# Finish phase: low-half weight splits, the second-bias add and the start-up order of ScalarE redistributed over GpSimd, VectorE and ScalarE

A Trainium2 kernel in raw Bass, reviewed for correctness before it was run.

## The reference

~~~python
import numpy as np
import jax
import jax.numpy as jnp
def _softmax(x, axis=-1):
    return jax.nn.softmax(x, axis=axis)
def _gelu(x):
    return jax.nn.gelu(x, approximate=True)
def _silu(x):
    return jax.nn.silu(x)
def _sigmoid(x):
    return jax.nn.sigmoid(x)
def _layernorm(x, axis=-1, eps=1e-05):
    m = jnp.mean(x, axis=axis, keepdims=True)
    v = jnp.var(x, axis=axis, keepdims=True)
    return (x - m) / jnp.sqrt(v + eps)
def _scatter_add(tgt, idx, src, axis=0):
    return tgt.at[idx].add(src)
def _segment_sum(src, seg, n):
    return jax.ops.segment_sum(src, seg, n)
kernel_name = 'mk_gnn_resnorm_d1_gnn_r8_e66906'
def setup_inputs(seed: int=0):
    np.random.seed(seed)
    _w = jnp.asarray
    def _rec_inputs():
        import jax
        import jax.numpy as jnp
        _gk = jax.random.key(seed)
        x = -6.415e-05 + 1 * jax.random.normal(jax.random.fold_in(_gk, 1), (2500, 512), jnp.float32)
        src = jax.random.randint(jax.random.fold_in(_gk, 2), (40000,), 0, 2500, jnp.int32)
        dst = jax.random.randint(jax.random.fold_in(_gk, 3), (40000,), 0, 2500, jnp.int32)
        _o = jnp.argsort(dst, stable=True)
        src = src[_o]
        dst = dst[_o]
        edge_type_10 = jax.random.randint(jax.random.fold_in(_gk, 12), (40000,), 0, 10, jnp.int32)
        edge_weight = 0.000747931 + 0.998196 * jax.random.normal(jax.random.fold_in(_gk, 13), (40000,), jnp.float32)
        return (x, src, dst, edge_type_10, edge_weight)
    x, src, dst, edge_type_10, edge_weight = _rec_inputs()
    def _L0_gnn_setup():
        import jax, jax.numpy as jnp
        import numpy as np
        N, E, H, D, C, L = (2500, 40000, 8, 64, 512, 2)
        def layer_norm(x, g, b, eps=1e-05):
            mu = x.mean(-1, keepdims=True)
            var = ((x - mu) ** 2).mean(-1, keepdims=True)
            return (x - mu) / jnp.sqrt(var + eps) * g + b
        key = jax.random.key(seed)
        ks = jax.random.split(key, 14)
        s = 0.02
        x = jax.random.normal(ks[0], (N, C), jnp.float32)
        edge_index = jax.random.randint(ks[1], (2, E), 0, N, jnp.int32)
        edge_type = jax.random.randint(ks[2], (E,), 0, 10, jnp.int32)
        edge_repre = jax.random.normal(ks[3], (E,), jnp.float32)
        Wq = jax.random.normal(ks[4], (L, C, C), jnp.float32) * s
        Wk = jax.random.normal(ks[5], (L, C, C), jnp.float32) * s
        Wv = jax.random.normal(ks[6], (L, C, C), jnp.float32) * s
        Ws = jax.random.normal(ks[7], (L, C, C), jnp.float32) * s
        bq = jnp.zeros((L, C), jnp.float32)
        bk = jnp.zeros((L, C), jnp.float32)
        bv = jnp.zeros((L, C), jnp.float32)
        bs = jnp.zeros((L, C), jnp.float32)
        W1 = jax.random.normal(ks[8], (C, 2 * C), jnp.float32) * s
        b1 = jnp.zeros((2 * C,), jnp.float32)
        W2 = jax.random.normal(ks[9], (2 * C, C), jnp.float32) * s
        b2 = jnp.zeros((C,), jnp.float32)
        ln_g = jnp.ones((C,), jnp.float32)
        ln_b = jnp.zeros((C,), jnp.float32)
        return {'x': x, 'edge_index': edge_index, 'edge_type': edge_type, 'edge_repre': edge_repre, 'Wq': Wq, 'bq': bq, 'Wk': Wk, 'bk': bk, 'Wv': Wv, 'bv': bv, 'Ws': Ws, 'bs': bs, 'W1': W1, 'b1': b1, 'W2': W2, 'b2': b2, 'ln_g': ln_g, 'ln_b': ln_b}
    _L0_gnn_all = _L0_gnn_setup()
    _L0_gnn_in = {k: v for k, v in _L0_gnn_all.items() if k in ('Wq', 'bq', 'Wk', 'bk', 'Wv', 'bv', 'Ws', 'bs', 'W1', 'b1', 'W2', 'b2', 'ln_g', 'ln_b')}
    del _L0_gnn_all
    return {'x': x, 'src': src, 'dst': dst, 'edge_type_10': edge_type_10, 'edge_weight': edge_weight, 'L0_gnn_Wq': _L0_gnn_in['Wq'], 'L0_gnn_bq': _L0_gnn_in['bq'], 'L0_gnn_Wk': _L0_gnn_in['Wk'], 'L0_gnn_bk': _L0_gnn_in['bk'], 'L0_gnn_Wv': _L0_gnn_in['Wv'], 'L0_gnn_bv': _L0_gnn_in['bv'], 'L0_gnn_Ws': _L0_gnn_in['Ws'], 'L0_gnn_bs': _L0_gnn_in['bs'], 'L0_gnn_W1': _L0_gnn_in['W1'], 'L0_gnn_b1': _L0_gnn_in['b1'], 'L0_gnn_W2': _L0_gnn_in['W2'], 'L0_gnn_b2': _L0_gnn_in['b2'], 'L0_gnn_ln_g': _L0_gnn_in['ln_g'], 'L0_gnn_ln_b': _L0_gnn_in['ln_b']}
def reference(x, src, dst, edge_type_10, edge_weight, L0_gnn_Wq, L0_gnn_bq, L0_gnn_Wk, L0_gnn_bk, L0_gnn_Wv, L0_gnn_bv, L0_gnn_Ws, L0_gnn_bs, L0_gnn_W1, L0_gnn_b1, L0_gnn_W2, L0_gnn_b2, L0_gnn_ln_g, L0_gnn_ln_b):
    import jax
    import jax.numpy as jnp
    def _L0_gnn_ref(x, edge_index, edge_type, edge_repre, Wq, bq, Wk, bk, Wv, bv, Ws, bs, W1, b1, W2, b2, ln_g, ln_b):
        import jax, jax.numpy as jnp
        import numpy as np
        N, E, H, D, C, L = (2500, 40000, 8, 64, 512, 2)
        def layer_norm(x, g, b, eps=1e-05):
            mu = x.mean(-1, keepdims=True)
            var = ((x - mu) ** 2).mean(-1, keepdims=True)
            return (x - mu) / jnp.sqrt(var + eps) * g + b
        src, dst = (edge_index[0], edge_index[1])
        enc = x
        scale = 1.0 / jnp.sqrt(jnp.float32(D))
        for l in range(L):
            q = (x @ Wq[l] + bq[l]).reshape(N, H, D)
            k = (x @ Wk[l] + bk[l]).reshape(N, H, D)
            v = (x @ Wv[l] + bv[l]).reshape(N, H, D)
            a = (q[dst] * k[src]).sum(-1) * scale
            amax = jax.ops.segment_max(a, dst, num_segments=N)
            amax = jnp.where(jnp.isfinite(amax), amax, 0.0)
            e = jnp.exp(a - amax[dst])
            denom = jax.ops.segment_sum(e, dst, num_segments=N)
            alpha = e / (denom[dst] + 1e-16)
            agg = jax.ops.segment_sum(alpha[:, :, None] * v[src], dst, num_segments=N).reshape(N, C)
            x = agg + (x @ Ws[l] + bs[l]) + enc
        x = layer_norm(x, ln_g, ln_b)
        x = jax.nn.relu(x @ W1 + b1) @ W2 + b2 + x
        x = layer_norm(x, ln_g, ln_b)
        return x + enc
    edge_index = jnp.stack([src, dst])
    x = _layernorm(x + _L0_gnn_ref(x, edge_index, edge_type_10, edge_weight, L0_gnn_Wq, L0_gnn_bq, L0_gnn_Wk, L0_gnn_bk, L0_gnn_Wv, L0_gnn_bv, L0_gnn_Ws, L0_gnn_bs, L0_gnn_W1, L0_gnn_b1, L0_gnn_W2, L0_gnn_b2, L0_gnn_ln_g, L0_gnn_ln_b), axis=-1)
    return x
_drawn_inputs = setup_inputs
def setup_inputs(seed=0):
    import zlib
    import numpy as np
    out = dict(_drawn_inputs(seed))
    spreads = {'L0_gnn_bq': (0.0, 0.8),
     'L0_gnn_bk': (0.0, 0.8),
     'L0_gnn_bv': (0.0, 0.1),
     'L0_gnn_bs': (0.0, 0.1),
     'L0_gnn_b1': (0.0, 0.542),
     'L0_gnn_b2': (0.0, 0.1),
     'L0_gnn_ln_g': (1.0, 0.2),
     'L0_gnn_ln_b': (0.0, 0.1)}
    factors = {'L0_gnn_Wq': 5.039, 'L0_gnn_Wk': 4.929}
    for name, (base, spread) in spreads.items():
        noise = np.random.default_rng([zlib.crc32(name.encode()), seed]).standard_normal(out[name].shape)
        drawn = base * np.exp(spread * noise) if base else spread * noise
        out[name] = jnp.asarray(drawn.astype(out[name].dtype))
    for name, factor in factors.items():
        out[name] = (out[name] * factor).astype(out[name].dtype)
    return out
~~~

## The kernel before

This version passed the check below.

Parts that the change does not touch are left out, as marked.

~~~python
import concourse.bass as bass
from concourse import mybir
from contextlib import ExitStack
F32 = mybir.dt.float32
F32R = mybir.dt.float32r
BF16 = mybir.dt.bfloat16
I32 = mybir.dt.int32
ALU = mybir.AluOpType
ACT = mybir.ActivationFunctionType
AX = mybir.AxisListType
P = 128
NODES, EDGES, C, HEADS, LAYERS = 2500, 40000, 512, 8, 2
HID = 2 * C
D = C // HEADS
KC = C // P
FC = HID // P
BLOCKS = -(-NODES // P)
ROWS = BLOCKS * P
TPS = 2
SE = TPS * P
EDGE_ROWS = -(-EDGES // SE)
STEPS = EDGE_ROWS + BLOCKS - 1
TILES = STEPS * TPS
STEP_GROUPS = 2
TABLE = STEP_GROUPS * P
CHUNKS = P // HEADS
CT = TILES // CHUNKS
SLOTS = CT * P
HALF = 8
BODY = 2 * HALF
RING = HALF
PRODS = 4
EVS, SUMS = 4, 2
SIDE_STEPS = [3, 4, 5, 6]
HOT_STEPS, HOTS = 2, 4
Q_PARTS = 3
AGG = C + HEADS
DVE_HEADS1, DVE_HEADS2 = 4, 5
BIG = 1e30
PAD_DST = 1 << 20
EPS = 1e-5
# ... lines 42 to 44 left out
class Phase:
    def __init__(self, nc, stack, tag):
        self.nc, self.stack, self.tag, self.sems = nc, stack, tag, []
    def sb(self, name, shape, dt=F32):
        return self.stack.enter_context(self.nc.sbuf_tensor(f"{self.tag}_{name}", shape, dt))
    def ps(self, name, shape):
        return self.stack.enter_context(self.nc.psum_tensor(f"{self.tag}_{name}", shape, F32))
    def sem(self, name):
        self.sems.append(self.nc.alloc_semaphore(f"{self.tag}_{name}"))
# ... lines 54 to 64 left out
def build_constants(nc, k):
    with ExitStack() as stack:
# ... lines 67 to 70 left out
        with nc.Block() as block:
            @block.gpsimd
            def _(pool):
                nc.gpsimd.iota(row_i[:], pattern=[[1, P]], base=0, channel_multiplier=0).then_inc(iotas_done, 1)
                nc.gpsimd.iota(col_i[:], pattern=[[0, 1]], base=0, channel_multiplier=1).then_inc(iotas_done, 1)
            @block.vector
            def _(dve):
# ... lines 78 to 84 left out
def build_step_tables(nc, k):
    with ExitStack() as stack:
# ... lines 87 to 138 left out
        with nc.Block() as block:
            @block.sync
            def _(sp):
# ... lines 142 to 146 left out
                sp.wait_ge(local_out, 16 * STEP_GROUPS)
            @block.gpsimd
            def _(pool):
                nc.gpsimd.iota(bound_i[:], pattern=[[P, BLOCKS + 1]], base=0,
                               channel_multiplier=0).then_inc(bound_in, 1)
                pool.wait_ge(rows_known, 1)
                for g in range(STEP_GROUPS):
                    at = bass.IndirectOffsetOnAxis(ap=row_i[:, g:g + 1], axis=0)
                    nc.gpsimd.indirect_dma_start(src_i[:, g, :], None, k.src, at).then_inc(src_in, 16)
                    nc.gpsimd.indirect_dma_start(sdst_i[:, g, :], None,
                                                 k.dst.rearrange("(r e) -> r e", e=SE), at).then_inc(sdst_in, 16)
            @block.vector
            def _(dve):
# ... lines 160 to 176 left out
                link(v.tensor_copy(stop_row[:], start_i[:, 0:BLOCKS]))
                link(v.tensor_tensor(n_steps[:], stop_row[:], first_row[:], ALU.subtract))
                link(v.tensor_tensor(passed[:], start[:, 1:], start[:, 0:BLOCKS], ALU.is_gt))
                link(v.tensor_tensor(n_steps[:], n_steps[:], passed[:], ALU.mult))
                link(v.memset(zeros[:], 0.0))
                link(v.tensor_tensor_scan(steps_end[:], n_steps[:], zeros[:], 0.0, ALU.add, ALU.add))
                link(v.tensor_tensor(lead[:], first_row[:], n_steps[:], ALU.add))
                link(v.tensor_tensor(lead[:], lead[:], steps_end[:], ALU.subtract))
                link(v.memset(lead_diff[:], 0.0))
                link(v.tensor_tensor(lead_diff[:, 0:BLOCKS - 1], lead[:, 1:], lead[:, 0:BLOCKS - 1], ALU.subtract))
                for g in range(STEP_GROUPS):
                    link(v.tensor_scalar(step_no[:, g:g + 1], k.iota_col[:], float(g * P), None, ALU.add))
# ... lines 189 to 202 left out
                for g in range(STEP_GROUPS):
                    link(v.tensor_scalar(local[:, g, :], sdst_f[:, g, :], block_lo[:, g:g + 1], None, ALU.subtract))
                link(v.tensor_scalar(inside[:], local[:], 0.0, None, ALU.is_ge))
                link(v.tensor_scalar(inside_hi[:], local[:], float(P), None, ALU.is_lt))
# ... lines 207 to 275 left out
def project(nc, k, layer):
    with ExitStack() as stack:
        ph = Phase(nc, stack, f"proj{layer}")
        OUTS = 2
        whole = lambda t, n: t.rearrange("p (c n) -> p c n", n=n)
        at_edges = k.edge[:].rearrange("p t h -> p (t h)")[:, 0:KC * C]
        at_q = k.q3[:, (BLOCKS - 3) * Q_PARTS * C:].bitcast(F32)[:, 0:KC * C]
        raw = [whole(at_edges, C), whole(at_q, C)]
        w = [[ph.sb(f"w{i}{part}", [P, KC, C], F32R) for part in ("hi", "lo")] for i in range(OUTS)]
        bias = ph.sb("bias", [P, OUTS + 1, C])
        x = ph.sb("x", [P, 2, C])
        enc = ph.sb("enc", [P, 2, C]) if layer else x
        skip = ph.sb("skip", [P, 2, C]) if layer else None
        inv = ph.sb("inv", [P, 2, HEADS]) if layer else None
        xt = ph.sb("xt", [P, 2, 2, KC, P], F32R)
        k_out = ph.sb("k_out", [P, 2, C])
# ... lines 292 to 295 left out
        raw_in = [ph.sem(f"raw_in{i}") for i in range(OUTS)]
        w_hi, w_lo = ph.sem("w_hi"), ph.sem("w_lo")
        bias_in = ph.sem("bias_in")
        enc_in = [ph.sem("enc_in0"), ph.sem("enc_in1")]
        skip_in = [ph.sem("skip_in0"), ph.sem("skip_in1")] if layer else None
        enc_free, skip_free = ph.sem("enc_free"), ph.sem("skip_free")
        x_ready, turned = ph.sem("x_ready"), ph.sem("turned")
# ... lines 303 to 310 left out
        with nc.Block() as block:
            @block.gpsimd
            def _(pool):
                for i, b in enumerate((k.bk, k.bq, k.bs)):
                    pool.dma_start(bias[:, i, :], b[layer].partition_broadcast(P)).then_inc(bias_in, 16)
                pool.wait_ge(bias_in, 16 * (OUTS + 1))
                def skip_base(b, u, it, first):
                    if not first:
                        pool.wait_ge(base_out[u], 16 * it)
                    pool.wait_ge(enc_in[u], 16 * (it + 1))
                    nc.gpsimd.tensor_tensor(base[:, u, :], enc[:, u, :], bias[:, OUTS, :], ALU.add).then_inc(enc_free, 1)
                    pool.wait_ge(enc_free, b + 3)
                    pool.sem_inc(stored_base, 1)
                    pool.dma_start(k.skip_d[layer][bass.ds(b * P, P), :], base[:, u, :]).then_inc(base_out[u], 16)
                def q_leftover(b, u):
                    pool.wait_ge(q_part, 2 * b + 1)
                    nc.gpsimd.tensor_tensor(q_out[:, u, :], q_out[:, u, :], q3_at(b, 0), ALU.subtract).then_inc(q_rest, 1)
                    pool.wait_ge(q_part, 2 * b + 2)
                    nc.gpsimd.tensor_tensor(q3_at(b, 2), q_out[:, u, :], q3_at(b, 1), ALU.subtract).then_inc(q_rest, 1)
                stored_base = ph.sem("stored_base")
                for u in range(2):
# ... lines 332 to 341 left out
            def _(pe):
                def turn(b, u, it):
                    if layer:
                        pe.wait_ge(x_ready, b + 1)
                    else:
                        pe.wait_ge(enc_in[u], 16 * (it + 1))
                    pe.wait_ge(lo_ready, b + 1)
# ... lines 349 to 371 left out
            def _(act):
# ... lines 373 to 391 left out
                for i in range(OUTS):
                    act.wait_ge(raw_in[i], 16)
                    nc.scalar.activation(w[i][0][:], raw[i], ACT.Copy).then_inc(w_hi, 1)
                    if i == 0:
                        high_part(0, 0, 0)
# ... lines 397 to 410 left out
            def _(dve):
# ... lines 412 to 420 left out
                def weight_low(i):
                    dve.wait_ge(w_hi, i + 1)
                    nc.vector.tensor_tensor(w[i][1][:], raw[i], w[i][0][:].bitcast(F32),
                                            ALU.subtract).then_inc(w_lo, 1)
                def assemble(b, u, it):
                    sums = k.work[:, bass.ds(b * AGG, C)]
# ... lines 427 to 439 left out
                def low_part(b, u):
                    dve.wait_ge(hi_ready, b + 1)
                    nc.vector.tensor_tensor(flat_xt(u, 1), xt_ps[u][:], flat_xt(u, 0).bitcast(F32),
                                            ALU.subtract).then_inc(lo_ready, 1)
                def outputs(b, u, it, ahead, beyond):
                    if beyond and layer:
# ... lines 446 to 468 left out
            def _(sp):
                for i, m in enumerate((k.Wk, k.Wq)):
                    sp.dma_start(raw[i], m[layer].rearrange("(c p) n -> p c n", p=P)).then_inc(raw_in[i], 16)
                with sp.Fori(0, BLOCKS // 2) as it:
                    for u in range(2):
# ... lines 474 to 483 left out
        ph.give_back()
def load_split(nc, sp, act, dve, source, raw, parts, raw_in, hi_done, lo_done):
    if sp is not None:
        sp.dma_start(raw, source.rearrange("(c p) n -> p c n", p=P)).then_inc(raw_in, 16)
    if act is not None:
        act.wait_ge(raw_in, 16)
        nc.scalar.activation(parts[0][:], raw, ACT.Copy).then_inc(hi_done, 1)
    if dve is not None:
        dve.wait_ge(hi_done, 1)
        nc.vector.tensor_tensor(parts[1][:], raw, parts[0][:].bitcast(F32), ALU.subtract).then_inc(lo_done, 1)
def side_product(nc, out, xt, w, c, done):
    for n, (a, b) in enumerate(((0, 0), (0, 1), (1, 0))):
# ... lines 496 to 498 left out
def gather_rows(nc, k, pool, table, rows, index, index_ready, asked, rows_used):
    sources = k.src_t[:].rearrange("p s t -> p (s t)")
    n = HALF * TPS
    nc.gpsimd.tensor_copy(index[:, 0, :], sources[:, 0:n]).then_inc(index_ready, 1)
    with pool.Fori(0, STEPS // BODY) as it:
        for q in range(2):
            half = 2 * it + q
            pool.wait_ge(index_ready, half + 1)
            for s in range(HALF):
# ... lines 508 to 510 left out
                if s == HALF - 1:
                    nc.gpsimd.tensor_copy(index[:, 1 - q, :], sources[:, bass.ds((half + 1) * n, n)]).then_inc(index_ready, 1)
                for t in range(TPS):
                    at = bass.IndirectOffsetOnAxis(ap=index[:, q, s * TPS + t:s * TPS + t + 1], axis=0)
                    nc.gpsimd.indirect_dma_start(rows[:, s, t, :], None, table, at).then_inc(k.rows_in[s], 16)
def score(nc, k, layer):
    with ExitStack() as stack:
# ... lines 518 to 526 left out
        prod = in_work(PRODS * TPS * C).rearrange("p (r t n) -> p r t n", t=TPS, n=C)
        raw = in_work(KC * C).rearrange("p (c n) -> p c n", n=C)
        bias, v_out = in_work(C), in_work(C)
        w = [ph.sb(f"w{part}", [P, KC, C], F32R) for part in ("hi", "lo")]
# ... lines 531 to 538 left out
        multiplied, act_summed, dve_summed = ph.sem("multiplied"), ph.sem("act_summed"), ph.sem("dve_summed")
        raw_in, w_hi, w_lo, bias_in = ph.sem("raw_in"), ph.sem("w_hi"), ph.sem("w_lo"), ph.sem("bias_in")
        xt_in = [ph.sem("xt_in0"), ph.sem("xt_in1")]
        v_product, v_done, v_stored = ph.sem("v_product"), ph.sem("v_done"), ph.sem("v_stored")
        half_edges = HALF * SE
        LOOPS = STEPS // BODY
        assert 2 * (LOOPS - 1) == BLOCKS
        with nc.Block() as block:
            @block.gpsimd
            def _(pool):
                gather_rows(nc, k, pool, k.k_d, rows, index, index_ready, asked, [multiplied])
            @block.sync
            def _(sp):
# ... lines 552 to 554 left out
                load(0, 0)
                load_split(nc, sp, None, None, k.Wv[layer], raw, w, raw_in, w_hi, w_lo)
                sp.dma_start(bias, k.bv[layer].partition_broadcast(P)).then_inc(bias_in, 16)
                def load_xt(node, u):
# ... lines 559 to 608 left out
            def _(dve):
# ... lines 610 to 637 left out
                one_hot(None, 0, 1)
                load_split(nc, None, None, dve, k.Wv[layer], raw, w, raw_in, w_hi, w_lo)
                dve.wait_ge(bias_in, 16)
                def body(it, with_v):
# ... lines 642 to 657 left out
            def _(act):
                act.sem_inc(act_summed, PRODS)
                load_split(nc, None, act, None, k.Wv[layer], raw, w, raw_in, w_hi, w_lo)
                with act.Fori(0, LOOPS) as it:
                    for s in range(BODY):
# ... lines 663 to 671 left out
def soften_collect(nc, k, layer):
    with ExitStack() as stack:
# ... lines 674 to 683 left out
        ev = ph.sb("ev", [P, EVS, TPS, AGG])
        raw = ph.sb("raw", [P, KC, C])
        w = [ph.sb(f"w{part}", [P, KC, C], F32R) for part in ("hi", "lo")]
        xt = ph.sb("xt", [P, 2, 2, KC, P], F32R)
# ... lines 688 to 702 left out
        summed, added = ph.sem("summed"), ph.sem("added")
        raw_in, w_hi, w_lo = ph.sem("raw_in"), ph.sem("w_hi"), ph.sem("w_lo")
        xt_in = [ph.sem("xt_in0"), ph.sem("xt_in1")]
        skip_product, skip_done = ph.sem("skip_product"), ph.sem("skip_done")
        base_in = [ph.sem("base_in0"), ph.sem("base_in1")]
        skip_stored = [ph.sem("skip_stored0"), ph.sem("skip_stored1")]
        LOOPS = STEPS // BODY
# ... lines 710 to 714 left out
        QUART = 4
        QUARTS = -(-CT // QUART)
        with nc.Block() as block:
            @block.gpsimd
            def _(pool):
                nc.gpsimd.memset(k.work[:], 0.0).then_inc(cleared, 1)
                gather_rows(nc, k, pool, k.v_d, rows, index, index_ready, asked, [ev_dve, ev_act])
            @block.sync
            def _(sp):
                load_split(nc, sp, None, None, k.Ws[layer], raw[:], w, raw_in, w_hi, w_lo)
                def load_block(node, u):
                    sp.dma_start(skip[:, u, :], k.skip_d[layer][bass.ds(node, P), :]).then_inc(base_in[u], 16)
# ... lines 727 to 792 left out
            def _(dve):
# ... lines 794 to 819 left out
                link(v.tensor_tensor(fwd[:], fwd[:], bwd[:], ALU.max))
                v.tensor_tensor(fwd[:], big[:, 0:SLOTS], fwd[:], ALU.subtract).then_inc(less_max, 1)
                for n, g in enumerate(range(0, CT, QUART)):
                    if n % 2 == 0:
# ... lines 824 to 859 left out
                dve.wait_ge(cleared, 1)
                load_split(nc, None, None, dve, k.Ws[layer], raw[:], w, raw_in, w_hi, w_lo)
                weigh(0, 0, 1)
                weigh(1, 1, 1)
# ... lines 864 to 878 left out
            def _(act):
                act.sem_inc(ev_act, RING)
                load_split(nc, None, act, None, k.Ws[layer], raw[:], w, raw_in, w_hi, w_lo)
                act.wait_ge(less_max, 1)
                nc.scalar.activation(bwd[:], fwd[:], ACT.Exp, scale=float(D) ** -0.5).then_inc(raised, 1)
# ... lines 884 to 903 left out
def finish(nc, k):
    GB = 4
    GROUPS = BLOCKS // GB
    GN = GB * P
    ZS = 4
    with ExitStack() as stack:
# ... lines 910 to 921 left out
        inv = ph.sb("inv", [P, GB, HEADS])
        y_stats, y_mean_var, y_scale = ph.sb("y_stats", [P, GB, 6]), ph.sb("y_mean_var", [P, GB, 2]), ph.sb("y_scale", [P, 2, GB])
        z_stats, z_mean_var, z_scale = ph.sb("z_stats", [P, 2, 6]), ph.sb("z_mean_var", [P, 2, 2]), ph.sb("z_scale", [P, 2, 2])
        yt_ps = [ph.ps(f"yt_ps{i}", [P, C]) for i in range(2)]
        h_ps = [ph.ps(f"h_ps{i}", [P, GN]) for i in range(2)]
        z_ps = [ph.ps(f"z_ps{i}", [P, C]) for i in range(2)]
        PIECES = 4
        with ExitStack() as early:
            raw_t = early.enter_context(nc.sbuf_tensor("mlp_raw", [P, PIECES, KC, C], F32))
        h_hi = ph.sb("h_hi", [P, FC, GN], F32R)
        h_lo = ph.sb("h_lo", [P, FC, GN], F32R)
        raw = [raw_t[:, i] for i in range(PIECES)]
        w1_v = k.W1.rearrange("(c p) n -> p c n", p=P)
        w2_v = k.W2.rearrange("(c p) n -> p c n", p=P)
        source = [w1_v[:, :, i * C:(i + 1) * C] for i in range(2)] + [w2_v[:, i * KC:(i + 1) * KC, :] for i in range(2)]
        split = [[part[:, :, i * C:(i + 1) * C] for part in w1] for i in range(2)]
        split += [[part[:, i * KC:(i + 1) * KC, :] for part in w2] for i in range(2)]
        const_in, b1_in = ph.sem("const_in"), ph.sem("b1_in")
        raw_in = [ph.sem(f"raw_in{i}") for i in range(PIECES)]
        w_hi, w1_lo, w2_lo = ph.sem("w_hi"), ph.sem("w1_lo"), ph.sem("w2_lo")
        skip_in, skip_free = ph.sem("skip_in"), ph.sem("skip_free")
        enc_in, enc_ready, enc_free = ph.sem("enc_in"), ph.sem("enc_ready"), ph.sem("enc_free")
        steps, var_known, std_known = ph.sem("steps"), ph.sem("var_known"), ph.sem("std_known")
        y_ready, turned, y_hi, y_lo = ph.sem("y_ready"), ph.sem("turned"), ph.sem("y_hi"), ph.sem("y_lo")
        y_b2 = ph.sem("y_b2")
        h_product, h_taken, h_split = ph.sem("h_product"), ph.sem("h_taken"), ph.sem("h_split")
        z_product, z_taken, out_ready = ph.sem("z_product"), ph.sem("z_taken"), ph.sem("out_ready")
        stored = [ph.sem(f"stored{i}") for i in range(ZS)]
        with nc.Block() as block:
            @block.sync
            def _(sp):
                def load_skip(g):
                    if g > 0:
                        sp.wait_ge(skip_free, g)
                    rows = k.skip_d[LAYERS - 1][g * GN:(g + 1) * GN, :]
                    sp.dma_start(skip[:], rows.rearrange("(i p) c -> p i c", p=P)).then_inc(skip_in, 16)
                def load_enc(g):
                    if g > 0:
                        sp.wait_ge(enc_free, g)
                    rows = k.x[g * GN:(g + 1) * GN, :]
                    sp.dma_start(enc[:], rows.rearrange("(i p) c -> p i c", p=P)).then_inc(enc_in, 16)
                def store(b):
                    sp.wait_ge(out_ready, b + 1)
                    rows = min(P, NODES - b * P)
                    sp.dma_start(k.out[b * P:b * P + rows, :], z[0:rows, b % ZS, :]).then_inc(stored[b % ZS], 16)
                load_skip(0)
                for t, a in ((gain, k.ln_g), (shift, k.ln_b)):
                    sp.dma_start(t[:], a.partition_broadcast(P)).then_inc(const_in, 16)
                for i in range(PIECES):
                    sp.dma_start(raw[i], source[i]).then_inc(raw_in[i], 16)
                with nc.allow_non_contiguous_dma(reason="a few hundred elements"):
                    sp.dma_start(b1[:], k.b1.rearrange("(c p) -> p c", p=P)).then_inc(b1_in, 16)
                sp.dma_start(b2[:], k.b2.partition_broadcast(P)).then_inc(const_in, 16)
                load_enc(0)
                load_skip(1)
                for g in range(GROUPS):
                    if g > 0:
                        store(GB * g - 2)
                        store(GB * g - 1)
                        load_enc(g)
                    if g + 2 < GROUPS:
                        load_skip(g + 2)
                    store(GB * g)
                    store(GB * g + 1)
                store(BLOCKS - 2)
                store(BLOCKS - 1)
                for i in range(ZS):
                    sp.wait_ge(stored[i], 16 * (BLOCKS // ZS))
            @block.gpsimd
            def _(pool):
                def y_plus_b2(g):
                    for i in range(GB):
                        pool.wait_ge(turned, GB * g + i + 1)
                        nc.gpsimd.tensor_tensor(y[:, g % 2, i, :], y[:, g % 2, i, :], b2[:], ALU.add).then_inc(y_b2, 1)
                def h_low(g):
                    for f in range(FC):
                        pool.wait_ge(h_taken, 2 * (FC * g + f + 1))
                        nc.gpsimd.tensor_tensor(h_lo[:, f, :], h_all[:, f % 2, :], h_hi[:, f, :].bitcast(F32),
                                                ALU.subtract).then_inc(h_split, 1)
                def twice_enc(g):
                    pool.wait_ge(enc_in, 16 * (g + 1))
                    nc.gpsimd.tensor_tensor(enc[:], enc[:], enc[:], ALU.add).then_inc(enc_ready, 1)
                    pool.wait_ge(enc_ready, 2 * g + 1)
                    nc.gpsimd.tensor_tensor(enc[:], enc[:], shift[:].unsqueeze(1).to_broadcast([P, GB, C]),
                                            ALU.add).then_inc(enc_ready, 1)
                for i in range(PIECES):
                    pool.wait_ge(w_hi, i + 1)
                    nc.gpsimd.tensor_tensor(split[i][1], raw[i], split[i][0].bitcast(F32), ALU.subtract
                                            ).then_inc(w1_lo if i < 2 else w2_lo, 1)
                pool.wait_ge(const_in, 48)
                y_plus_b2(0)
                pool.wait_ge(w2_lo, 2)
                for g in range(GROUPS):
                    h_low(g)
                    twice_enc(g)
                    if g + 1 < GROUPS:
                        y_plus_b2(g + 1)
            @block.vector
            def _(dve):
                v = nc.vector
                marks, roots = [0], [0]
                def mark(ins):
                    marks[0] += 1
                    ins.then_inc(steps, 1)
                    return marks[0]
                def after(m):
                    dve.wait_ge(steps, m)
                def inverse_root(scale):
                    roots[0] += 1
                    dve.wait_ge(std_known, roots[0])
                    return mark(v.reciprocal(scale[:, 1], scale[:, 0]))
                def first_norms(g):
                    par = g % 2
                    group = k.work[:, GB * g * AGG:GB * (g + 1) * AGG].rearrange("p (i n) -> p i n", n=AGG)
                    by_head = lambda t: t.rearrange("p i (h d) -> p i h d", d=D)
                    if g > 0:
                        dve.wait_ge(y_ready, GB * g)
                    after(mark(v.tensor_scalar(inv[:], group[:, :, C:AGG], 1e-16, None, ALU.add)))
                    after(mark(v.reciprocal(inv[:], inv[:])))
                    if g >= 2:
                        dve.wait_ge(z_taken, GB * (g - 1))
                    after(mark(v.tensor_tensor(by_head(y[:, par]), by_head(group[:, :, 0:C]),
                                               inv[:].unsqueeze(3).to_broadcast([P, GB, HEADS, D]), ALU.mult)))
                    dve.wait_ge(skip_in, 16 * (g + 1))
                    after(mark(v.tensor_tensor(y[:, par], y[:, par], skip[:], ALU.add)))
                    dve.sem_inc(skip_free, 1)
                    done = [mark(v.bn_stats(y_stats[:, i], y[:, par, i, :])) for i in range(GB)]
                    for i in range(GB):
                        after(done[i])
                        last = v.bn_aggr(y_mean_var[:, i], y_stats[:, i])
                    last.then_inc(var_known, 1)
                    scaled = inverse_root(y_scale)
                    if g == 0:
                        dve.wait_ge(const_in, 32)
                    for i in range(GB):
                        done[i] = mark(v.scalar_tensor_tensor(y[:, par, i, :], y[:, par, i, :], y_mean_var[:, i, 0:1], gain[:],
                                                              ALU.subtract, ALU.mult))
                    after(scaled)
                    for i in range(GB):
                        after(done[i])
                        v.scalar_tensor_tensor(y[:, par, i, :], y[:, par, i, :], y_scale[:, 1, i:i + 1], shift[:],
                                               ALU.mult, ALU.add).then_inc(y_ready, 1)
                def y_low(g, i):
                    b = GB * g + i
                    dve.wait_ge(y_hi, b + 1)
                    v.tensor_tensor(yt_lo[:, :, i * P:(i + 1) * P], yt_ps[i % 2][:].rearrange("p (c n) -> p c n", c=KC),
                                    yt_hi[:, :, i * P:(i + 1) * P].bitcast(F32), ALU.subtract).then_inc(y_lo, 1)
                def moments(b):
                    j = b % 2
                    after(mark(v.bn_stats(z_stats[:, j], z[:, b % ZS, :])))
                    last = v.bn_aggr(z_mean_var[:, j], z_stats[:, j])
                    if j == 1:
                        last.then_inc(var_known, 1)
                def take(b):
                    dve.wait_ge(z_product, b + 1)
                    dve.wait_ge(y_b2, b + 1)
                    if b >= ZS:
                        dve.wait_ge(stored[b % ZS], 16 * (b // ZS))
                    v.tensor_tensor(z[:, b % ZS, :], z_ps[b % 2][:], y[:, b // GB % 2, b % GB, :], ALU.add).then_inc(z_taken, 1)
                    dve.wait_ge(z_taken, b + 1)
                    if b >= 2:
                        dve.wait_ge(out_ready, b // 2 * 2)
                    moments(b)
                def last_norms(pair):
                    g = pair[0] // GB
                    known = [0, 0]
                    after(inverse_root(z_scale))
                    for n, b in enumerate(pair):
                        at = z[:, b % ZS, :]
                        known[n] = mark(v.scalar_tensor_tensor(at, at, z_mean_var[:, b % 2, 0:1], gain[:], ALU.subtract, ALU.mult))
                    dve.wait_ge(enc_ready, 2 * (g + 1))
                    for n, b in enumerate(pair):
                        after(known[n])
                        at = z[:, b % ZS, :]
                        known[n] = mark(v.scalar_tensor_tensor(at, at, z_scale[:, 1, b % 2:b % 2 + 1], enc[:, b % GB, :], ALU.mult, ALU.add))
                    for n, b in enumerate(pair):
                        after(known[n])
                        moments(b)
                    if pair[1] % GB == GB - 1:
                        dve.sem_inc(enc_free, 1)
                    after(inverse_root(z_scale))
                    for n, b in enumerate(pair):
                        at = z[:, b % ZS, :]
                        v.tensor_scalar(at, at, z_mean_var[:, b % 2, 0:1], z_scale[:, 1, b % 2:b % 2 + 1],
                                        ALU.subtract, ALU.mult).then_inc(out_ready, 1)
                first_norms(0)
                for i in range(GB):
                    y_low(0, i)
                for g in range(GROUPS):
                    if g > 0:
                        pair = (GB * g - 2, GB * g - 1)
                        for b in pair:
                            take(b)
                        last_norms(pair)
                    if g + 1 < GROUPS:
                        first_norms(g + 1)
                    pair = (GB * g, GB * g + 1)
                    for b in pair:
                        take(b)
                    if g + 1 < GROUPS:
                        y_low(g + 1, 0)
                        y_low(g + 1, 1)
                    last_norms(pair)
                    if g + 1 < GROUPS:
                        y_low(g + 1, 2)
                        y_low(g + 1, 3)
                pair = (BLOCKS - 2, BLOCKS - 1)
                for b in pair:
                    take(b)
                last_norms(pair)
            @block.scalar
            def _(act):
                roots = [0]
                def root(scale, mean_var):
                    roots[0] += 1
                    act.wait_ge(var_known, roots[0])
                    nc.scalar.activation(scale[:, 0], mean_var[:, :, 1], ACT.Sqrt, bias=k.eps[:, 0:1]).then_inc(std_known, 1)
                def y_high(g, blocks):
                    for i in blocks:
                        act.wait_ge(turned, GB * g + i + 1)
                        nc.scalar.activation(yt_hi[:, :, i * P:(i + 1) * P], yt_ps[i % 2][:].rearrange("p (c n) -> p c n", c=KC),
                                             ACT.Copy).then_inc(y_hi, 1)
                def h_high(g, f):
                    n = FC * g + f
                    act.wait_ge(h_product, n + 1)
                    if n >= 2:
                        act.wait_ge(h_split, n - 1)
                    nc.scalar.activation(h_all[:, f % 2, :], h_ps[f % 2][:], ACT.Relu, bias=b1[:, f:f + 1]).then_inc(h_taken, 1)
                    nc.scalar.activation(h_hi[:, f, :], h_ps[f % 2][:], ACT.Relu, bias=b1[:, f:f + 1]).then_inc(h_taken, 1)
                for i in range(PIECES):
                    act.wait_ge(raw_in[i], 16)
                    nc.scalar.activation(split[i][0], raw[i], ACT.Copy).then_inc(w_hi, 1)
                act.wait_ge(b1_in, 16)
                root(y_scale, y_mean_var)
                y_high(0, range(GB))
                act.wait_ge(w1_lo, 2)
                for g in range(GROUPS):
                    for f in range(FC):
                        if g > 0 and f in (0, 2):
                            root(z_scale, z_mean_var)
                        if g + 1 < GROUPS and f == (6 if g > 0 else 5):
                            root(y_scale, y_mean_var)
                        h_high(g, f)
                    root(z_scale, z_mean_var)
                    if g + 1 < GROUPS:
                        y_high(g + 1, range(0, 2))
                    root(z_scale, z_mean_var)
                    if g + 1 < GROUPS:
                        y_high(g + 1, range(2, GB))
                root(z_scale, z_mean_var)
                root(z_scale, z_mean_var)
            @block.tensor
            def _(pe):
                def turn(g, i):
                    b = GB * g + i
                    pe.wait_ge(y_ready, b + 1)
                    if b >= 2:
                        pe.wait_ge(y_lo, b - 1)
                    for c in range(KC):
                        last = nc.tensor.transpose(yt_ps[i % 2][:, c * P:(c + 1) * P],
                                                   y[:, g % 2, i, c * P:(c + 1) * P], k.ident[:])
                    last.then_inc(turned, 1)
                def hidden(g):
                    pe.wait_ge(y_lo, GB * (g + 1))
                    for f in range(FC):
                        n = FC * g + f
                        if g == 0 and f % KC == 0:
                            pe.wait_ge(w1_lo, f // KC + 1)
                        if n >= 2:
                            pe.wait_ge(h_taken, 2 * (n - 1))
                        split_product(nc, h_ps[f % 2][:], lambda c: w1[0][:, c, f * P:(f + 1) * P],
                                      lambda c: w1[1][:, c, f * P:(f + 1) * P], lambda c: yt_hi[:, c, :],
                                      lambda c: yt_lo[:, c, :], range(KC)).then_inc(h_product, 1)
                def result(g, i):
                    b = GB * g + i
                    if b >= 2:
                        pe.wait_ge(z_taken, b - 1)
                    at = slice(i * P, (i + 1) * P)
                    for f in range(FC):
                        if i == 0:
                            pe.wait_ge(h_split, FC * g + f + 1)
                            if g == 0 and f % KC == 0:
                                pe.wait_ge(w2_lo, f // KC + 1)
                        for n, (a, w) in enumerate(((h_hi, w2[0]), (h_hi, w2[1]), (h_lo, w2[0]))):
                            last = nc.tensor.matmul(z_ps[i % 2][:], a[:, f, at], w[:, f, :],
                                                    start=f == 0 and n == 0, stop=f == FC - 1 and n == 2)
                    last.then_inc(z_product, 1)
                for i in range(GB):
                    turn(0, i)
                for g in range(GROUPS):
                    hidden(g)
                    for i in range(GB):
                        result(g, i)
                        if g + 1 < GROUPS and i in (1, 2):
                            turn(g + 1, 2 * i - 2)
                            turn(g + 1, 2 * i - 1)
def graph_attention(nc, x, src, dst, Wq, bq, Wk, bk, Wv, bv, Ws, bs, W1, b1, W2, b2, ln_g, ln_b, out):
    k = Shared()
    k.x, k.src, k.dst, k.out = x, src, dst, out
    k.Wq, k.bq, k.Wk, k.bk, k.Wv, k.bv, k.Ws, k.bs = Wq, bq, Wk, bk, Wv, bv, Ws, bs
    k.W1, k.b1, k.W2, k.b2, k.ln_g, k.ln_b = W1, b1, W2, b2, ln_g, ln_b
    k.k_d, k.v_d = (nc.dram_tensor(n, [ROWS, C], F32).ap() for n in ("k_rows", "v_rows"))
    k.skip_d = [nc.dram_tensor(f"skip_rows{layer}", [ROWS, C], F32).ap() for layer in range(LAYERS)]
    k.xt_d = nc.dram_tensor("x_turned", [ROWS, 2 * C], F32).ap()
    k.local_d = nc.dram_tensor("local_dst", [TABLE * SE], BF16).ap()
# ... lines 1227 to 1250 left out
_WEIGHTS = ["Wq", "bq", "Wk", "bk", "Wv", "bv", "Ws", "bs", "W1", "b1", "W2", "b2", "ln_g", "ln_b"]
def kernel(**inputs):
# ... lines 1253 to 1265 left out
    args = {n: nc.dram_tensor(f"in_{n}", a.shape, mybir.dt.from_np(a.dtype), kind="ExternalInput").ap()
            for n, a in arrays.items()}
    out = nc.dram_tensor("out_0", (NODES, C), F32, kind="ExternalOutput").ap()
# ... lines 1269 to 1272 left out
~~~

## The change

The change shortens the start of the MLP phase. ScalarE takes the first layer-norm root and the first group's transposed high parts before it rounds the W2 pieces, so the first normalisation no longer queues behind all four weight loads. GpSimd keeps only the low halves of W1, and VectorE computes the low halves of W2 after its first `y_low` calls. The first group's `b2` add moves behind `h_low(0)`, since it is needed only when `take(0)` runs.

~~~diff
--- before.py
+++ after.py
@@ -1003,17 +1003,17 @@
                     nc.gpsimd.tensor_tensor(enc[:], enc[:], enc[:], ALU.add).then_inc(enc_ready, 1)
                     pool.wait_ge(enc_ready, 2 * g + 1)
                     nc.gpsimd.tensor_tensor(enc[:], enc[:], shift[:].unsqueeze(1).to_broadcast([P, GB, C]),
                                             ALU.add).then_inc(enc_ready, 1)
-                for i in range(PIECES):
+                for i in (0, 1):
                     pool.wait_ge(w_hi, i + 1)
-                    nc.gpsimd.tensor_tensor(split[i][1], raw[i], split[i][0].bitcast(F32), ALU.subtract
-                                            ).then_inc(w1_lo if i < 2 else w2_lo, 1)
+                    nc.gpsimd.tensor_tensor(split[i][1], raw[i], split[i][0].bitcast(F32), ALU.subtract).then_inc(w1_lo, 1)
                 pool.wait_ge(const_in, 48)
-                y_plus_b2(0)
                 pool.wait_ge(w2_lo, 2)
                 for g in range(GROUPS):
                     h_low(g)
+                    if g == 0:
+                        y_plus_b2(0)
                     twice_enc(g)
                     if g + 1 < GROUPS:
                         y_plus_b2(g + 1)
             @block.vector
@@ -1106,8 +1106,11 @@
                                         ALU.subtract, ALU.mult).then_inc(out_ready, 1)
                 first_norms(0)
                 for i in range(GB):
                     y_low(0, i)
+                for i in (2, 3):
+                    dve.wait_ge(w_hi, i + 1)
+                    v.tensor_tensor(split[i][1], raw[i], split[i][0].bitcast(F32), ALU.subtract).then_inc(w2_lo, 1)
                 for g in range(GROUPS):
                     if g > 0:
                         pair = (GB * g - 2, GB * g - 1)
                         for b in pair:
@@ -1147,14 +1150,18 @@
                     if n >= 2:
                         act.wait_ge(h_split, n - 1)
                     nc.scalar.activation(h_all[:, f % 2, :], h_ps[f % 2][:], ACT.Relu, bias=b1[:, f:f + 1]).then_inc(h_taken, 1)
                     nc.scalar.activation(h_hi[:, f, :], h_ps[f % 2][:], ACT.Relu, bias=b1[:, f:f + 1]).then_inc(h_taken, 1)
-                for i in range(PIECES):
+                def weight_high(i):
                     act.wait_ge(raw_in[i], 16)
                     nc.scalar.activation(split[i][0], raw[i], ACT.Copy).then_inc(w_hi, 1)
+                root(y_scale, y_mean_var)
+                weight_high(0)
+                weight_high(1)
+                y_high(0, range(GB))
+                weight_high(2)
+                weight_high(3)
                 act.wait_ge(b1_in, 16)
-                root(y_scale, y_mean_var)
-                y_high(0, range(GB))
                 act.wait_ge(w1_lo, 2)
                 for g in range(GROUPS):
                     for f in range(FC):
                         if g > 0 and f in (0, 2):
~~~

## The check

The check is the build for the chip, then a run in the instruction-level simulator with its race detector on. The run must end, and the outputs must be finite and agree with the reference within bounds. The ways it can end:

A. it passes
B. a data race: two accesses to the same memory (SBUF, PSUM or DRAM) that nothing orders, a PSUM bank conflict among them
C. a semaphore race: a wait that different increments can meet, or an increment or clear that is not ordered with a wait and can change what the wait sees
D. deadlock or hang: instructions wait on each other for ever, whether the build finds the cycle, the simulator stops, or the run times out
E. NaN or inf turns up in an output or on the way
F. wrong values: finite, but they differ from the reference by more than the check allows
G. a read of memory that was never written or still holds another tile's data, or an access out of bounds
H. the build refuses the kernel: no space, an operand or instruction that the hardware rules do not allow, or a check of the builder such as low-precision accumulation
I. the chip stops the program with an error

## The review, before the run

**Storage shared by `raw` and `h_hi`/`h_lo`.** This is the main hazard. `mlp_raw` is released before `h_hi` and `h_lo` are allocated. It holds 4 pieces of 4·512·4 = 8 KiB per partition, and `h_hi` and `h_lo` are 16 KiB each. In allocation order, `h_hi` covers pieces 0 and 1 and `h_lo` covers pieces 2 and 3. The earlier version supports this layout: it let ScalarE write `h_hi` with only `act.wait_ge(w1_lo, 2)` while GpSimd could still be reading pieces 2 and 3, and it passed.
- Pieces 0 and 1 are still read by GpSimd. ScalarE still waits `w1_lo` 2 before the first `h_high`.
- Pieces 2 and 3 are now read by VectorE, which increments `w2_lo` on each subtract. GpSimd, the writer of `h_lo`, keeps `pool.wait_ge(w2_lo, 2)` before `h_low(0)`.
- ScalarE's own reads of pieces 2 and 3 are covered too, because VectorE waited `w_hi` 3 and 4 first.

**Semaphore counts.**
- `w_hi` rises 1 to 4 from ScalarE alone, in the order 0, 1, 2, 3. GpSimd waits 1 and 2; VectorE waits 3 and 4.
- `w1_lo` gets two increments from GpSimd and `w2_lo` two from VectorE, so each has one producer.
- PE waits `w2_lo` at `f // KC + 1`. Piece 2 is `w2[:, 0:4]` and is done first, so the index matches.
- The roots keep their sequence (y0, y1, z, z, …) on both engines, so `var_known` and `std_known` still pair up.

**Deadlock at start-up.**
- ScalarE's first root needs `var_known` 1, which VectorE reaches from `skip_in` and `k.work` alone.
- `y_high(0, …)` needs `turned` 1 to 4. `turn(0,2)` and `turn(0,3)` need `y_lo` 1 and 2, which VectorE supplies from `y_hi`. None of this needs GpSimd or W2.
- VectorE then waits `w_hi` 3 and 4. ScalarE issues those right after `y_high`, needing only `raw_in[2]` and `raw_in[3]`.
- GpSimd's `w2_lo` 2 follows, then `h_low(0)`. ScalarE at n=2 waits `h_split` 1, which GpSimd supplies after `h_taken` 2.
- ScalarE's root at f=5 needs `first_norms(1)`, which VectorE reaches straight after the W2 subtracts.

**The moved `y_plus_b2(0)`.** It needs `turned` 1 to 4, long satisfied by then. `take(0)` waits `y_b2` 1. PE's `result(0,0)` and `result(0,1)` do not need it, and `result(0,2)` waits `z_taken` 1, reachable once GpSimd finishes `h_low(0)`. The in-place write to `y[:, 0]` follows PE's transposes. It precedes `first_norms(2)`, which waits `z_taken` 4, through `y_b2`. `enc_ready` and `y_plus_b2(1)` keep their order.

**PSUM.** The `yt_ps`, `h_ps` and `z_ps` handshakes are unchanged. The new VectorE instructions touch SBUF only.

**Legality and numerics.** The subtract has the same operands and float32r output as `weight_low`, which already runs on VectorE. It computes the same residual. VectorE with two SBUF inputs may hold off GpSimd, which costs time only.

**Least trusted place.** `dve.wait_ge(const_in, 32)` counts on `gain` and `shift`, but the `b2` load also raises `const_in`. Previously VectorE got there only after ScalarE had seen all four `raw_in` and `b1_in`, so both constants had very likely landed. Now the root comes first and the wait does real work.

The Trainium skill's "DMA: Bandwidth & Descriptors" page warns that transfers in flight on one semaphore can fill each other's counts. Here `b2` is queued on the same issuer behind 4 MiB of weights and `b1`, so the first 32 counts should come from `gain` and `shift`. The increments and the wait are textually unchanged, and `b2` was already unordered with that wait in the passing version. A check that objects to this pattern should have objected before. GpSimd still waits for all 48 before it reads `b2`.

**Uninitialised reads.** `y_mean_var` is complete at `var_known` 1. `b1_in` is still awaited before the first ReLU.

Chances: A 88%, B 3%, C 4%, D 2%, E 0.5%, F 1%, G 0.5%, H 0.5%, I 0.5%.

Forecast: A

## The result

The version failed with a semaphore race.

~~~text
SemaphoreRace: DVE (I-13850) waits for semaphore $206 mlp_const_in >= 32, which can be met by SP (I-13606) (incremented it to 16), SP (I-13607) (incremented it to 32) and also by SP (I-13607) (incremented it to 32), SP (I-13613) (incremented it to 48): on hardware the wait may pass after either.
~~~

## The repair

A later version passed the same check. Against the failing version:

~~~diff
--- before.py
+++ after.py
@@ -930,19 +930,19 @@
             raw_t = early.enter_context(nc.sbuf_tensor("mlp_raw", [P, PIECES, KC, C], F32))
         h_hi = ph.sb("h_hi", [P, FC, GN], F32R)
         h_lo = ph.sb("h_lo", [P, FC, GN], F32R)
         raw = [raw_t[:, i] for i in range(PIECES)]
         w1_v = k.W1.rearrange("(c p) n -> p c n", p=P)
         w2_v = k.W2.rearrange("(c p) n -> p c n", p=P)
         source = [w1_v[:, :, i * C:(i + 1) * C] for i in range(2)] + [w2_v[:, i * KC:(i + 1) * KC, :] for i in range(2)]
         split = [[part[:, :, i * C:(i + 1) * C] for part in w1] for i in range(2)]
         split += [[part[:, i * KC:(i + 1) * KC, :] for part in w2] for i in range(2)]
-        const_in, b1_in = ph.sem("const_in"), ph.sem("b1_in")
+        const_in, bias_in = ph.sem("const_in"), ph.sem("bias_in")
         raw_in = [ph.sem(f"raw_in{i}") for i in range(PIECES)]
         w_hi, w1_lo, w2_lo = ph.sem("w_hi"), ph.sem("w1_lo"), ph.sem("w2_lo")
         skip_in, skip_free = ph.sem("skip_in"), ph.sem("skip_free")
         enc_in, enc_ready, enc_free = ph.sem("enc_in"), ph.sem("enc_ready"), ph.sem("enc_free")
         steps, var_known, std_known = ph.sem("steps"), ph.sem("var_known"), ph.sem("std_known")
         y_ready, turned, y_hi, y_lo = ph.sem("y_ready"), ph.sem("turned"), ph.sem("y_hi"), ph.sem("y_lo")
         y_b2 = ph.sem("y_b2")
         h_product, h_taken, h_split = ph.sem("h_product"), ph.sem("h_taken"), ph.sem("h_split")
         z_product, z_taken, out_ready = ph.sem("z_product"), ph.sem("z_taken"), ph.sem("out_ready")
@@ -964,20 +964,20 @@
                     sp.wait_ge(out_ready, b + 1)
                     rows = min(P, NODES - b * P)
                     sp.dma_start(k.out[b * P:b * P + rows, :], z[0:rows, b % ZS, :]).then_inc(stored[b % ZS], 16)
                 load_skip(0)
                 for t, a in ((gain, k.ln_g), (shift, k.ln_b)):
                     sp.dma_start(t[:], a.partition_broadcast(P)).then_inc(const_in, 16)
                 for i in range(PIECES):
                     sp.dma_start(raw[i], source[i]).then_inc(raw_in[i], 16)
                 with nc.allow_non_contiguous_dma(reason="a few hundred elements"):
-                    sp.dma_start(b1[:], k.b1.rearrange("(c p) -> p c", p=P)).then_inc(b1_in, 16)
-                sp.dma_start(b2[:], k.b2.partition_broadcast(P)).then_inc(const_in, 16)
+                    sp.dma_start(b1[:], k.b1.rearrange("(c p) -> p c", p=P)).then_inc(bias_in, 16)
+                sp.dma_start(b2[:], k.b2.partition_broadcast(P)).then_inc(bias_in, 16)
                 load_enc(0)
                 load_skip(1)
                 for g in range(GROUPS):
                     if g > 0:
                         store(GB * g - 2)
                         store(GB * g - 1)
                         load_enc(g)
                     if g + 2 < GROUPS:
                         load_skip(g + 2)
@@ -1001,19 +1001,20 @@
                 def twice_enc(g):
                     pool.wait_ge(enc_in, 16 * (g + 1))
                     nc.gpsimd.tensor_tensor(enc[:], enc[:], enc[:], ALU.add).then_inc(enc_ready, 1)
                     pool.wait_ge(enc_ready, 2 * g + 1)
                     nc.gpsimd.tensor_tensor(enc[:], enc[:], shift[:].unsqueeze(1).to_broadcast([P, GB, C]),
                                             ALU.add).then_inc(enc_ready, 1)
                 for i in (0, 1):
                     pool.wait_ge(w_hi, i + 1)
                     nc.gpsimd.tensor_tensor(split[i][1], raw[i], split[i][0].bitcast(F32), ALU.subtract).then_inc(w1_lo, 1)
-                pool.wait_ge(const_in, 48)
+                pool.wait_ge(const_in, 32)
+                pool.wait_ge(bias_in, 32)
                 pool.wait_ge(w2_lo, 2)
                 for g in range(GROUPS):
                     h_low(g)
                     if g == 0:
                         y_plus_b2(0)
                     twice_enc(g)
                     if g + 1 < GROUPS:
                         y_plus_b2(g + 1)
             @block.vector
@@ -1154,19 +1155,19 @@
                 def weight_high(i):
                     act.wait_ge(raw_in[i], 16)
                     nc.scalar.activation(split[i][0], raw[i], ACT.Copy).then_inc(w_hi, 1)
                 root(y_scale, y_mean_var)
                 weight_high(0)
                 weight_high(1)
                 y_high(0, range(GB))
                 weight_high(2)
                 weight_high(3)
-                act.wait_ge(b1_in, 16)
+                act.wait_ge(bias_in, 32)
                 act.wait_ge(w1_lo, 2)
                 for g in range(GROUPS):
                     for f in range(FC):
                         if g > 0 and f in (0, 2):
                             root(z_scale, z_mean_var)
                         if g + 1 < GROUPS and f == (6 if g > 0 else 5):
                             root(y_scale, y_mean_var)
                         h_high(g, f)
                     root(z_scale, z_mean_var)
~~~

## Which parts matter

Each of these was run through the same check:

- the repair without its part at lines 1010 to 1010 (from `pool.wait_ge(const_in, 48)`) of the failing version: deadlocked ("DeadlockException: Deadlock detected! / simulate(): machine quiescent with 47 timeline(s) still parked — deadlock: /   core 0 I-13620: parked on SemWait { wait: SyncWait { sync_type: semaphore, id: 233, ant_name: Some("mlp_out_ready"), wait_mode: sem_ge_imm, wait_value: Some(1), wait_reg: None }, receive_overhead_ns: 0 }")

## Why

**The fault.** One semaphore, `const_in`, counts three SP transfers of 16 each: `gain`, `shift` and `b2`. It ends at 48. In `first_norms(0)` VectorE runs `dve.wait_ge(const_in, 32)` before it reads `gain[:]` and then `shift[:]`. A total of 32 out of 48 does not name which two transfers are complete.

**How the message comes about.** SP's trace order is `gain`, `shift`, four weight pieces, `b1`, `b2`. That fits the printed numbers: I-13606 and I-13607 are `gain` and `shift`, and six transfers after `shift` I-13613 is `b2`. SP waits for nothing among these, because `load_skip(0)` skips its wait. So `b2` may be in flight when VectorE waits. The tool finds that 32 can be met by `gain` and `shift`, or by `shift` and `b2`. In the second case `gain` may not have arrived.

**What the change took away.** The wait and its increments are the same text in both versions. What changed is what stands before the wait. VectorE reaches it after `inverse_root(y_scale)`, which waits for ScalarE's first `root`.
- Before, `root(y_scale, y_mean_var)` followed `act.wait_ge(raw_in[i], 16)` for all four pieces and `act.wait_ge(b1_in, 16)`. SP issued all of those transfers after `gain` and `shift`.
- After, that `root` is ScalarE's first instruction and needs only `var_known` 1. VectorE raises that from `k.work` and `skip_in`. Nothing that follows `gain` and `shift` on SP's queue has been awaited any more.

The Trainium skill's "DMA: Bandwidth & Descriptors" page says that a semaphore increment lands only after every earlier write from the same DMA engine. By that rule, a complete 16-engine weight load implies that `gain` and `shift` have landed. This is the likely reason the earlier version passed. How the checker reasons is not shown, so this remains an inference.

**The repair.** `b2` now raises `bias_in` instead of `const_in`. Then `const_in` ends at 32, and `dve.wait_ge(const_in, 32)` waits for everything on it. This is a cure: only one set of increments can meet the wait, and the set includes both constants.

The remaining lines keep the other counts right.
- `b1` and `b2` share `bias_in`, which ends at 32. ScalarE's wait therefore becomes `act.wait_ge(bias_in, 32)`, again the full total. A wait of 16 there would repeat the fault (not run).
- GpSimd's `pool.wait_ge(const_in, 48)` becomes 32 on each semaphore.

The run without that last part shows that it must go with the rest. `const_in` then stops at 32, so GpSimd waits at 48 for ever, ahead of `h_low(0)`. Later in code order, ScalarE at `n` = 2 of `h_high` waits for `h_split` 1, which only `h_low` raises. PE then never finishes `hidden(0)`, VectorE stays in `first_norms(1)`, whose `inverse_root` needs the root that ScalarE takes at `f` = 5, and SP stays at `store(0)`, waiting for `mlp_out_ready` 1 as printed. That part repairs a count; it does not itself remove the race.

No line of the repair touches the work moved between engines or ScalarE's new order. Both stay in the version that passed. Merging `b1` with `b2` is not essential by the code: a semaphore for `b2` alone, with `b1_in` kept, should do as well (not run).

## On a chip

It could do harm, though probably rarely: the same DMA page says that transfers in flight on one semaphore can fill each other's counts, because each runs on up to 16 engines that finish independently. If eight engines had finished all three transfers (24) and eight only `gain` (8), the sum would be 32 with half of `shift` missing, and VectorE could use stale constants. That needs some engines to be through their share of 4 MiB of weights before others finish `shift`; no chip run is shown.

## The review in hindsight

The review found the exact wait, named it least trusted, cited the right page, and still gave C only 4%. It even wrote "Now the root comes first and the wait does real work."

The step that went wrong is the inference in "`b2` was already unordered with that wait in the passing version. A check that objects to this pattern should have objected before." The first sentence is true, but the second goes by the text of the wait and increments, as if the verdict depended on that alone. The review had noted that before the change "both constants had very likely landed", yet took this for likelihood and did not ask whether the earlier waits proved that `gain` and `shift` were complete before VectorE arrived. The old ScalarE order, with `raw_in` and `b1_in` ahead of `root`, most likely did, and the diff moves those waits behind `root`.

"so the first 32 counts should come from `gain` and `shift`" is an argument from likely timing, not from an ordering. The arithmetic 32 < 48, with no SP wait ahead of `b2` and, after the change, no awaited transfer behind `gain` and `shift`, was enough to show the race in the printed code.

## What to carry to other kernels

For every semaphore raised by several transfers, compare each wait with the final total: for a wait below it, look for what orders the later increments after the wait or proves the earlier transfers complete. When a change moves an instruction ahead of other waits, list what those waits had been guaranteeing to engines downstream, because an untouched wait can lose its protection that way. Being issued far apart on one queue is no such ordering. When a transfer moves to another semaphore, recount every wait on both; on the semaphore that lost the transfer a wait left at the old total hangs, as the partial repair did, and on the one that gained it such a wait can pass early.
